# A change to a kernel

A Trainium2 kernel in Tile. Each change is traced through the code before it is run; then its result is given, and at the end why.

## The inputs

From the reference program:

~~~python
kernel_name = 'mk_seq_postln_d1_jaxref_r8_c759ae'
_drawn_inputs = setup_inputs
def setup_inputs(seed: int=0):
    np.random.seed(seed)
    _w = jnp.asarray
    def _L0_attn_setup():
        import jax, jax.numpy as jnp
        import numpy as np
        D_MODEL = 128
        N_HEADS = 16
        WINDOW = 32
        SEQ = 512
        BATCH = 1
        NEG_INF = -1e+30
        key = jax.random.key(seed)
        ks = jax.random.split(key, 5)
        scale = 0.02
        inp = {'x': jax.random.normal(ks[0], (BATCH, SEQ, D_MODEL), jnp.float32)}
        for i, name in enumerate(['Wq', 'Wk', 'Wv', 'Wo']):
            inp[name] = jax.random.normal(ks[1 + i], (D_MODEL, D_MODEL), jnp.float32) * scale
        for name in ['bq', 'bk', 'bv', 'bo']:
            inp[name] = jnp.zeros((D_MODEL,), jnp.float32)
        return inp
    _L0_attn_in = _L0_attn_setup()
    def _L0_ffn_setup():
        import jax, jax.numpy as jnp
        import numpy as np
        B, S, D, E, F, TOP_K = (4, 256, 128, 8, 512, 2)
        key = jax.random.key(seed)
        k0, k1, k2, k3 = jax.random.split(key, 4)
        init = lambda k, shape, fan: (jax.random.normal(k, shape, jnp.float32) / np.sqrt(fan)).astype(jnp.float32)
        return {'x': jax.random.normal(k0, (B, S, D), jnp.float32), 'gate_w': init(k1, (D, E), D), 'w1': init(k2, (E, D, F), D), 'b1': jnp.zeros((E, F), jnp.float32), 'w2': init(k3, (E, F, D), F), 'b2': jnp.zeros((E, D), jnp.float32)}
    _L0_ffn_in = _L0_ffn_setup()
    _d = {'L0_attn_x': _L0_attn_in['x'], 'L0_attn_Wq': _L0_attn_in['Wq'], 'L0_attn_bq': _L0_attn_in['bq'], 'L0_attn_Wk': _L0_attn_in['Wk'], 'L0_attn_bk': _L0_attn_in['bk'], 'L0_attn_Wv': _L0_attn_in['Wv'], 'L0_attn_bv': _L0_attn_in['bv'], 'L0_attn_Wo': _L0_attn_in['Wo'], 'L0_attn_bo': _L0_attn_in['bo'], 'L0_ffn_gate_w': _L0_ffn_in['gate_w'], 'L0_ffn_w1': _L0_ffn_in['w1'], 'L0_ffn_b1': _L0_ffn_in['b1'], 'L0_ffn_w2': _L0_ffn_in['w2'], 'L0_ffn_b2': _L0_ffn_in['b2']}
    _x0 = _d['L0_attn_x']
    _d['L0_attn_x'] = jax.random.normal(jax.random.fold_in(jax.random.key(seed), 1), (32, 256, 128), dtype=_x0.dtype)
    del _x0
    return _d
def setup_inputs(seed=0):
    import zlib
    import numpy as np
    out = dict(_drawn_inputs(seed))
    spreads = {'L0_attn_bq': (0.0, 0.8),
     'L0_attn_bk': (0.0, 0.8),
     'L0_attn_bv': (0.0, 0.1),
     'L0_attn_bo': (0.0, 0.1),
     'L0_ffn_b1': (0.0, 0.1),
     'L0_ffn_b2': (0.0, 0.1)}
    factors = {'L0_attn_Wq': 7.801, 'L0_attn_Wk': 7.443}
    for name, (base, spread) in spreads.items():
        noise = np.random.default_rng([zlib.crc32(name.encode()), seed]).standard_normal(out[name].shape)
        drawn = base * np.exp(spread * noise) if base else spread * noise
        out[name] = jnp.asarray(drawn.astype(out[name].dtype))
    for name, factor in factors.items():
        out[name] = (out[name] * factor).astype(out[name].dtype)
    return out
~~~

## The kernel

This version passes the check below. Parts that the changes do not touch are left out, as marked.

~~~python
import heapq
import math
from contextlib import ExitStack
import concourse.bass as bass
import concourse.tile as tile
from concourse import mybir
from concourse.bass import ts
from concourse.masks import make_identity
from concourse._compat import with_exitstack
F32 = mybir.dt.float32
BF16 = mybir.dt.bfloat16
I32 = mybir.dt.int32
SP = mybir.EngineType.SP
PE = mybir.EngineType.PE
ACT = mybir.EngineType.Activation
DVE = mybir.EngineType.DVE
POOL = mybir.EngineType.Pool
AFTER = mybir.DependencyInfo(mybir.DependencyClass.Sync, mybir.DependencyReason.DATA)
AF = mybir.ActivationFunctionType
ALU = mybir.AluOpType
AX = mybir.AxisListType
PSUM = bass.MemoryType.PSUM
P = 128
TB = 512
NT = TB // P
W = 32
NEG = -1.0e30
EPS = 1e-5
SEGMENTS = (12, 4)
RMAX = 21
UNIT = 8.14
DUE = dict(
# ... lines 33 to 35 left out
    gather=31.35,
# ... lines 37 to 40 left out
    select=2.37,
# ... lines 42 to 48 left out
SWITCH = -0.26
ROUNDS = (1, 2, 3, 4, 5, 6, 7, 8, 9, 10, 11, 12, 13, 14, 15, 16)
ROUND_DUE = 31.65
PACE = dict(
    PE=1.145,
    ACT=1.063,
    DVE=1.282,
    POOL=1.033,
    SP=0.803,
)
ROUND = 1.5 * 2.0**23
def bcast(ap, axis, n):
    ap = ap.unsqueeze(axis)
    shape = list(ap.shape)
    shape[axis] = n
    return ap.to_broadcast(shape)
class Plan:
    LATENCY = {PE: 0.3, ACT: 0.15, DVE: 0.06, POOL: 0.15, SP: 0.05}
    PACE = {PE: PACE["PE"], ACT: PACE["ACT"], DVE: PACE["DVE"], POOL: PACE["POOL"], SP: PACE["SP"]}
    def __init__(self, **units):
        self.free = dict(units)
        self.stages, self.by_key = [], {}
    def add(self, key, costs, run, needs=(), due=0.0, takes=(), gives=(), rest=(), table=None, wait=0.0):
        g = dict(
            key=key, costs=costs, run=run, needs=list(needs), due=due, takes=takes, gives=gives,
            rest=rest,
            table=table, wait=wait, n=len(self.stages), then=[],
        )
        self.stages.append(g)
        self.by_key[key] = g
    def order(self):
# ... lines 80 to 86 left out
        def later(t, what, x):
            nonlocal count
            count += 1
            heapq.heappush(coming, (t, count, what, x))
# ... lines 91 to 93 left out
        while coming:
# ... lines 95 to 112 left out
            for e in engines:
# ... lines 114 to 135 left out
                if g["rest"]:
                    later(now + cost, "rest", g)
                later(now + cost + self.LATENCY[e] + g["wait"], "end", g)
        stuck = {g["key"]: g["takes"] for r in ready.values() for g in r}
        assert len(out) == len(self.stages), (stuck, self.free)
# ... lines 141 to 160 left out
):
    nc = tc.nc
    B, S, D = x.shape
    E, _, F = w1.shape
    H = 16
    HD = D // H
    HG = P // W
    NG = H // HG
    NB = S // W
    NBLK = B * S // TB
    FC = F // P
    DE = D + E
    WC = F + FC * D + FC + D
    SCALE = 1.0 / math.sqrt(HD)
    xf = x.rearrange("b s d -> (b s) d").rearrange("(n j p) d -> n p j d", j=NT, p=P)
    of = out.rearrange("b s d -> (b s) d").rearrange("(n j p) d -> n p j d", j=NT, p=P)
    const = ctx.enter_context(tc.tile_pool(name="const", bufs=1))
    io = ctx.enter_context(tc.tile_pool(name="io", bufs=3))
    p1 = ctx.enter_context(tc.tile_pool(name="p1", bufs=1))
    p2 = ctx.enter_context(tc.tile_pool(name="p2", bufs=2))
    p3 = ctx.enter_context(tc.tile_pool(name="p3", bufs=3))
    small = ctx.enter_context(tc.tile_pool(name="small", bufs=3))
    keep = ctx.enter_context(tc.tile_pool(name="keep", bufs=1))
    wpool = ctx.enter_context(tc.tile_pool(name="wpool", bufs=6))
    dram = ctx.enter_context(tc.tile_pool(name="dram", bufs=1, space=bass.MemoryType.DRAM))
    ps_s = ctx.enter_context(tc.tile_pool(name="ps_s", bufs=1, space=PSUM))
    ps_m = ctx.enter_context(tc.tile_pool(name="ps_m", bufs=1, space=PSUM))
    ps_h = ctx.enter_context(tc.tile_pool(name="ps_h", bufs=2, space=PSUM))
    ps_y = ctx.enter_context(tc.tile_pool(name="ps_y", bufs=1, space=PSUM))
    segs = []
    for n in SEGMENTS:
        R = n * TB // P + 2
        nt = E * R + E
        segs.append(dict(
            first=sum(g["n"] for g in segs), n=n, R=R, nt=nt,
            xs=dram.tile([nt * P, D], F32, name=f"xs_{len(segs)}"),
            ys=dram.tile([nt * P, D], I32, name=f"ys_{len(segs)}"),
            scatters=[], reads=[], writes=[],
        ))
    seg_of = [g for g in segs for _ in range(g["n"])]
    assert len(seg_of) == NBLK
    xt = {}
    def load_x(i):
        xt[i] = io.tile([P, NT, D], F32, tag="x", name=f"x_{i}")
        nc.sync.dma_start(xt[i], xf[i])
    load_x(0)
    NR = E * FC + 4
    rows = const.tile([NR, P], F32, name="rows")
# ... lines 209 to 212 left out
    wq_sb = const.tile([P, D], F32, name="wq_sb")
    wk_sb = const.tile([P, D], F32, name="wk_sb")
    wv_sb = const.tile([P, D], F32, name="wv_sb")
    wog = const.tile([P, DE], F32, name="wog")
    gate_sb = const.tile([P, E], F32, name="gate_sb")
    for t, src in ((wq_sb, Wq), (wk_sb, Wk), (wv_sb, Wv), (wog[:, 0:D], Wo), (gate_sb, gate_w)):
        nc.sync.dma_start(t, src)
    wcat = dram.tile([E, P, WC], F32, name="wcat")
# ... lines 221 to 227 left out
    ident = const.tile([P, DE], F32, name="ident")
    make_identity(nc, ident[:, 0:P])
    idn = ident[:, 0:P]
    qm4 = const.tile([P, NG, HG], F32, name="qm4")
# ... lines 232 to 234 left out
        pattern=[[-W, NG], [-HD, HG]], channel_multiplier=1,
# ... lines 236 to 238 left out
        pattern=[[W, NG], [HD, HG]], channel_multiplier=-1,
    )
    qmask = const.tile([P, HG], F32, name="qmask")
    nc.vector.tensor_reduce(qmask, qm4.rearrange("p g h -> p h g"), AX.X, ALU.add)
    def ps(shape, name):
        return ps_m.tile(shape, F32, tag="m", name=name)
    bias_ps = ps([P, NR], "bias_ps")
    nc.tensor.transpose(bias_ps, rows, idn[:NR, :NR])
    biases = const.tile([P, NR], F32, name="biases")
    nc.vector.tensor_copy(biases, bias_ps)
    nc.scalar.dma_start(
        wcat[:, :, F + FC * D : F + FC * D + FC].rearrange("e p c -> p e c"),
        biases[:, 0 : E * FC].rearrange("p (e c) -> p e c", c=FC),
    )
    bq_c, bk_c, bv_c, bo_c = (biases[:, E * FC + n : E * FC + n + 1] for n in range(4))
    bqm = const.tile([P, HG], F32, name="bqm")
    nc.vector.tensor_scalar(bqm, qmask, bq_c, None, ALU.mult)
    am_f = const.tile([P, NB, 2 * W], F32, name="am_f")
    nc.gpsimd.memset(am_f, 0.0)
# ... lines 258 to 268 left out
    amask = const.tile([P, NB, 2 * W], BF16, name="amask")
    nc.vector.tensor_copy(amask, am_f)
    pick = const.tile([P, HG, W], BF16, name="pick")
    pick_f = const.tile([P, W], F32, name="pick_f")
# ... lines 273 to 276 left out
    ones_bd = const.tile([P, HG, HD], F32, name="ones_bd")
# ... lines 278 to 283 left out
    cen = const.tile([P, P], F32, name="cen")
# ... lines 285 to 291 left out
    woT = const.tile([P, P], F32, name="woT")
# ... lines 293 to 296 left out
    wvg = const.tile([P, DE], F32, name="wvg")
# ... lines 298 to 302 left out
    bb = const.tile([P, 2, P], F32, name="bb")
# ... lines 304 to 306 left out
    nc.tensor.matmul(b_ps, bb[:, 0, :], wog, start=True, stop=False)
    nc.tensor.matmul(b_ps, bb[:, 1, :], ident, start=False, stop=True)
    brow = const.tile([P, DE], F32, name="brow")
    nc.vector.tensor_copy(brow, b_ps)
    rev = const.tile([P, E], F32, name="rev")
    nc.gpsimd.iota(rev, pattern=[[-1, E]], base=E, channel_multiplier=0,
                   allow_small_or_imprecise_dtypes=True)
    cnt_f = const.tile([P, 2, P], F32, name="cnt_f")
    nc.gpsimd.memset(cnt_f, 1.0)
    nc.gpsimd.affine_select(
        out=cnt_f[:, 0, :], in_=cnt_f[:, 0, :], compare_op=ALU.is_gt, fill=0.0, base=0,
        pattern=[[1, P]], channel_multiplier=-1,
    )
    cnt_w = const.tile([P, 2, P], BF16, name="cnt_w")
    nc.vector.tensor_copy(cnt_w, cnt_f)
    tri = const.tile([1, E + 1, E + 1], F32, name="tri")
# ... lines 323 to 325 left out
        pattern=[[1, E + 1], [-1, E + 1]], channel_multiplier=0,
    )
    iota_r = const.tile([1, RMAX], F32, name="iota_r")
    nc.gpsimd.iota(iota_r, pattern=[[1, RMAX]], base=0, channel_multiplier=0,
                   allow_small_or_imprecise_dtypes=True)
    minus_half = const.tile([P, NT], F32, name="minus_half")
    nc.gpsimd.memset(minus_half, -0.5)
    zero_t = const.tile([P, D], F32, name="zero_t")
    nc.gpsimd.memset(zero_t, 0.0)
    v_bds = []
    for n in range(2):
        t = const.tile([P, TB // W, D], F32, name=f"v_bd_{n}")
        nc.gpsimd.memset(t, 0.0)
        v_bds.append(t)
    for g in segs:
        for e in range(E):
            r = (E * g["R"] + e) * P
            nc.sync.dma_start(g["xs"][r : r + P], zero_t)
        base = const.tile([P, E + 1], F32, name=f"base_{g['first']}")
        nc.gpsimd.iota(base, pattern=[[g["R"] * P, E + 1]], base=0, channel_multiplier=0,
                       allow_small_or_imprecise_dtypes=True)
        g["base"] = base
        done = const.tile([1, E + 1], F32, name=f"done_{g['first']}")
        nc.gpsimd.iota(done, pattern=[[g["R"] // 2, E + 1]], base=0, channel_multiplier=0,
                       allow_small_or_imprecise_dtypes=True)
        g["done"] = done
    bank = ps_y.tile([P, 2 * 2 * P], F32, name="bank")
    xT_bank = bank[:, 0 : 2 * P]
    y_bank = bank[:, 2 * P :].rearrange("p (n d) -> p n d", d=D)
    issued = {}
    def apart(engine, dma, others, reason):
        if issued.get(engine) in others:
            engine.nop()
        ins = issued[engine] = dma()
        for o in others:
            tc.declare_no_dep(ins.ins, o.ins, reason=reason)
        return ins
    def after(ins, others, reason):
        for o in others:
            tc.add_manual_dep(ins.ins, o.ins.name, AFTER, reason=reason)
    hush = [None]
    def copy(engine, out, in_):
        nc.scalar.copy(out, in_) if engine is ACT else nc.vector.tensor_copy(out, in_)
    st = [dict() for _ in range(NBLK)]
    def x_transposed(i):
        t = ps([P, TB], f"x_ps_{i}")
        for j in range(NT):
            nc.tensor.transpose(t[:, ts(j, P)], xt[i][:, j, :], idn)
        st[i]["x_ps"] = t
    def x_copied(i, engine):
        st[i]["xT"] = p1.tile([P, TB], F32, tag="xT", name=f"xT_{i}")
        copy(engine, st[i]["xT"], st[i]["x_ps"])
    def project(i):
        d = st[i]
        t = ps_s.tile([P, NG, TB], F32, tag="s", name=f"qkv_ps_{i}")
        nc.tensor.matmul(t[:, 0, :], wq_sb, d["xT"], start=True, stop=True)
        nc.tensor.matmul(t[:, 1, :], wk_sb, d["xT"], start=True, stop=True)
        for j in range(NT):
            nc.tensor.matmul(
                t[:, 2 + j // 2, (j % 2) * DE : (j % 2 + 1) * DE], d["xT"][:, ts(j, P)], wvg,
                start=True, stop=True,
            )
        d["qkv"] = t
    def q_spread(i, h, engine):
        d = st[i]
        if "q_bd" not in d:
            d["q_bd"] = p1.tile([P, TB // W, HG, W], F32, tag="q_bd", name=f"q_bd_{i}")
        out = d["q_bd"][:, :, h, :]
        in_ = d["qkv"][:, 0, :].rearrange("p (n q) -> p n q", q=W)
        bias, scale = bqm[:, h : h + 1], qmask[:, h : h + 1]
        if engine is ACT:
            nc.scalar.activation(out, in_, AF.Identity, bias=bias, scale=scale)
        else:
            nc.vector.tensor_scalar(out, in_, scale, bias, ALU.mult, ALU.add)
    def k_biased(i, engine):
        kT = st[i]["kT"] = p1.tile([P, TB], F32, tag="kT", name=f"kT_{i}")
        in_ = st[i]["qkv"][:, 1, :]
        if engine is ACT:
            nc.scalar.activation(kT, in_, AF.Identity, bias=bk_c)
        else:
            nc.vector.tensor_scalar(kT, in_, bk_c, None, ALU.add)
    def v_copied(i, engine):
        vx = st[i]["vx"] = p1.tile([P, NT, DE], F32, tag="vx", name=f"vx_{i}")
        copy(
            engine, vx.rearrange("p (a b) c -> p a b c", b=2),
            st[i]["qkv"][:, 2:4, 0 : 2 * DE].rearrange("p a (b c) -> p a b c", c=DE),
        )
    def v_out(i):
        vd = st[i]["vd"] = dram.tile([TB, D], F32, name=f"vd_{i}")
        nc.sync.dma_start(vd.rearrange("(j p) c -> p j c", p=P), st[i]["vx"][:, :, 0:D])
    def v_in(i, h):
        nc.sync.dma_start(
            v_bds[i % 2][h * W : (h + 1) * W, :, h * W : (h + 1) * W],
            st[i]["vd"][:, h * W : (h + 1) * W].rearrange("(n k) c -> k n c", k=W),
        )
    def x_bias(i):
        vx = st[i]["vx"]
        xb = p2.tile([P, NT, DE], F32, tag="xb", name=f"xb_{i}")
        nc.gpsimd.tensor_tensor(xb[:, :, 0:D], xt[i], bcast(brow[:, 0:D], 1, NT), ALU.add)
        nc.gpsimd.tensor_tensor(
            xb[:, :, D:DE], vx[:, :, D:DE], bcast(brow[:, D:DE], 1, NT), ALU.add
        )
        st[i]["xb"] = xb
    def scores(i, u):
        d = st[i]
        t = ps_s.tile([P, NG, NB, 2 * W], F32, tag="s", name=f"s_ps_{i}_{u}")
# ... lines 432 to 450 left out
        d["s", u] = p1.tile([P, NG, NB, 2 * W], F32, tag="s", name=f"s_{i}_{u}")
    def greatest(i, u, half):
        d = st[i]
        d["mx", u, half] = small.tile([P, 2 * NB], F32, tag="mx", name=f"mx_{i}_{u}_{half}")
        src = d["s_ps", u][:, 2 * half : 2 * half + 2].rearrange("p g n k -> p (g n) k")
        nc.vector.tensor_reduce(d["mx", u, half], src, AX.X, ALU.max)
    def less_max(i, u, half):
        d = st[i]
        gs = slice(2 * half, 2 * half + 2)
        nc.vector.tensor_tensor(
            d["s", u][:, gs].rearrange("p g n k -> p (g n) k"),
            d["s_ps", u][:, gs].rearrange("p g n k -> p (g n) k"),
            bcast(d["mx", u, half], 2, 2 * W), ALU.subtract,
        )
    def exps(i, u, half):
        s = st[i]["s", u][:, 2 * half : 2 * half + 2].rearrange("p g n k -> p (g n k)")
        nc.scalar.activation(s, s, AF.Exp, scale=SCALE)
    def transposed(i, u, half):
        gs = slice(2 * half, 2 * half + 2)
        if half == 0:
            st[i]["pT", u] = p1.tile([P, NG, NB * 2 * W], F32, tag="pT", name=f"pT_{i}_{u}")
        nc.vector.transpose(
            st[i]["pT", u][:, gs].rearrange("p g k -> p (g k)"),
            st[i]["s", u][:, gs].rearrange("p g n k -> p (g n k)"),
        )
# ... lines 476 to 496 left out
    def inverse(i, u):
        r = p2.tile([P, S], F32, tag="r", name=f"r_{i}_{u}")
        nc.scalar.activation(r, st[i]["a", u][:, 1, :], AF.Ln)
        nc.scalar.activation(r, r, AF.Exp, scale=-1.0)
        st[i]["r", u] = r
    def scaled(i, u):
        aT = p1.tile([P, S], F32, tag="aT", name=f"aT_{i}_{u}")
        nc.vector.tensor_tensor(aT, st[i]["a", u][:, 0, :], st[i]["r", u], ALU.mult)
        st[i]["aT", u] = aT
    def output(i, u):
        d = st[i]
        t = ps([P, 2, DE], f"o_ps_{i}_{u}")
        for j in range(2):
            nc.tensor.matmul(t[:, j, :], d["aT", u][:, ts(j, P)], wog, start=True, stop=True)
        d["o", u] = t
    def residual(i, u):
        d = st[i]
        xr = p2.tile([P, 2, DE], F32, tag="xr", name=f"xr_{i}_{u}")
        nc.vector.tensor_tensor(xr, d["o", u], d["xb"][:, 2 * u : 2 * u + 2], ALU.add)
        d["xr", u] = xr
    def measured(i, u):
        st[i]["mv", u] = moments(st[i]["xr", u], 2, f"a{i}_{u}")
    def moments(src, n, name):
        bn = small.tile([P, n, 6], F32, tag="bn", name=f"bn_{name}")
        mv = small.tile([P, n, 2], F32, tag="mv", name=f"mv_{name}")
        for j in range(n):
            nc.vector.bn_stats(bn[:, j, :], src[:, j, 0:D])
            nc.vector.bn_aggr(mv[:, j, :], bn[:, j, :])
        return mv
    def root(mv, n, name):
        rstd = small.tile([P, n], F32, tag="rstd", name=f"rstd_{name}")
        nc.gpsimd.tensor_scalar(rstd, mv[:, :, 1], EPS, None, ALU.add)
        nc.gpsimd.tensor_tensor(rstd, rstd, minus_half[:, 0:n], ALU.pow)
        return rstd
    def rooted(i, u):
        st[i]["rstd", u] = root(st[i]["mv", u], 2, f"a{i}_{u}")
    def normed(i, u):
        d = st[i]
        if u == 0:
            d["x1"] = keep.tile([P, NT, D], F32, name=f"x1_{i}")
            d["lg"] = small.tile([P, NT, E], F32, tag="lg", name=f"lg_{i}")
        js = slice(2 * u, 2 * u + 2)
        xr, mv, rstd = d["xr", u], d["mv", u], d["rstd", u]
        nmr = small.tile([P, 2], F32, tag="nmr", name=f"nmr_{i}_{u}")
        nc.vector.scalar_tensor_tensor(nmr, mv[:, :, 0], -1.0, rstd, ALU.mult, ALU.mult)
        nc.vector.tensor_tensor(d["lg"][:, js, :], xr[:, :, D:DE], bcast(rstd, 2, E), ALU.mult)
        d["nmr", u] = nmr
    def applied(i, u, engine):
        d = st[i]
        xr, mv, rstd, nmr = (d[k, u] for k in ("xr", "mv", "rstd", "nmr"))
        for j in range(2):
            out, in_ = d["x1"][:, 2 * u + j, :], xr[:, j, 0:D]
            if engine is ACT:
                nc.scalar.activation(
                    out, in_, AF.Identity, bias=nmr[:, j : j + 1], scale=rstd[:, j : j + 1]
                )
            else:
                nc.vector.tensor_scalar(
                    out, in_, mv[:, j, 0:1], rstd[:, j : j + 1], ALU.subtract, ALU.mult
                )
    def tiny(i, shape, tag, dtype=F32):
        return small.tile(shape, dtype, tag=tag, name=f"{tag}_{i}")
    def choose(i):
        d = st[i]
        full = [P, NT, E]
        lg = d["lg"]
        kk = tiny(i, [P, 2, NT, E], "kk")
        def first_of_greatest(vals, n):
            m = tiny(i, [P, NT], f"m{n}")
            nc.vector.tensor_reduce(m, vals, AX.X, ALU.max)
            k = kk[:, n - 1]
            nc.vector.tensor_tensor(k, vals, bcast(m, 2, E), ALU.is_equal)
            nc.vector.tensor_tensor(k, k, bcast(rev, 1, NT), ALU.mult)
            r = tiny(i, [P, NT], f"r{n}")
            nc.vector.tensor_reduce(r, k, AX.X, ALU.max)
            nc.vector.tensor_tensor(k, k, bcast(r, 2, E), ALU.is_equal)
            return m, k
        m1, k1 = first_of_greatest(lg, 1)
        lg2 = tiny(i, full, "lg2")
        nc.vector.scalar_tensor_tensor(lg2, k1, NEG, lg, ALU.mult, ALU.add)
        m2, k2 = first_of_greatest(lg2, 2)
        mb = tiny(i, full, "mb", BF16)
        nc.vector.tensor_tensor(mb, k1, k2, ALU.add)
        gap = tiny(i, [P, NT], "gap")
        nc.vector.tensor_tensor(gap, m1, m2, ALU.subtract)
        d.update(kk=kk, mb=mb, gap=gap)
    def ranks(i):
        mb = st[i]["mb"]
        r_ps = ps([P, NT + 1, E], f"r_ps_{i}")
        nc.tensor.matmul(
            r_ps[:, 0:NT, :], cnt_w[:, 0, :], mb, start=True, stop=False, skip_group_check=True
        )
        for j in range(NT):
            nc.tensor.matmul(
                r_ps[:, j + 1 : NT + 1, :], cnt_w[:, 1, :], bcast(mb[:, j, :], 1, NT - j),
                start=False, stop=(j == NT - 1), skip_group_check=True,
            )
        st[i]["r_ps"] = r_ps
    def place(i):
        d, g = st[i], seg_of[i]
        r_ps, kk, base = d["r_ps"], d["kk"], g["base"]
        pos = tiny(i, [P, NT, E], "pos")
        nc.vector.tensor_tensor(pos, r_ps[:, 0:NT, :], bcast(base[:, 0:E], 1, NT), ALU.add)
        nbase = const.tile([P, E + 1], F32, name=f"base_{i}_next")
        nc.vector.tensor_tensor(nbase[:, 0:E], base[:, 0:E], r_ps[:, NT, :], ALU.add)
        nc.vector.tensor_copy(nbase[:, E : E + 1], base[:, E : E + 1])
        g["base"] = nbase
        nc.vector.tensor_tensor(kk, kk, bcast(pos, 1, 2), ALU.mult)
        rows = keep.tile([P, 2, NT], I32, name=f"rows_{i}")
        with nc.allow_low_precision(reason="whole numbers below 2**24"):
            nc.vector.tensor_reduce(rows, kk, AX.X, ALU.add)
        d["rows"] = rows
    def scatter(i, j, n):
        d, g = st[i], seg_of[i]
        ins = apart(
            nc.gpsimd,
            lambda: nc.gpsimd.indirect_dma_start(
                g["xs"], bass.IndirectOffsetOnAxis(ap=d["rows"][:, n, j : j + 1], axis=0),
                d["x1"][:, j, :], None,
            ),
# ... lines 617 to 621 left out
    def share(i):
        d = st[i]
        th = tiny(i, [P, NT], "th")
        nc.scalar.activation(th, d["gap"], AF.Tanh, scale=0.5)
        d["th"] = th
    def shared(i):
        th = st[i]["th"]
        c = keep.tile([P, NT, 2], F32, name=f"c_{i}")
        nc.vector.tensor_scalar(c[:, :, 0], th, 0.5, 0.5, ALU.mult, ALU.add)
        nc.vector.tensor_scalar(c[:, :, 1], th, -0.5, 0.5, ALU.mult, ALU.add)
        st[i]["c"] = c
    def certain(n):
        return max(0, (n * 2 * TB - E * (2 * P - 1) + 2 * P - 1) // (2 * P))
    def select(i, last):
        d, g = st[i], seg_of[i]
        rows = P if last else 2 * P
# ... lines 638 to 659 left out
        G = tiny(i, [1, RMAX, E], "G")[:, 0:m, :]
# ... lines 661 to 673 left out
        if last:
            tail = tiny(i, [1, E], "tail", I32)
            nc.vector.tensor_copy(tail, g["base"][0:1, 0:E])
            for e in range(E):
                r = nc.values_load(
                    tail[0:1, e : e + 1], engines=[SP], min_val=0, max_val=(g["nt"] - 1) * P,
                    skip_runtime_bounds_check_because="counts of a segment's tokens bound it",
                )
                ins = apart(
                    nc.sync, lambda: nc.sync.dma_start(g["xs"][bass.ds(r, P), :], zero_t),
                    g["scatters"] + g["reads"], "rows after all tokens of the expert",
                )
                g["scatters"] = g["scatters"] + [ins]
            d["scattered"] = g["scatters"]
        else:
# ... lines 689 to 692 left out
            nd = const.tile(row, F32, name=f"done_{i}_next")
            nc.vector.tensor_tensor(nd, dn, g["done"], ALU.add)
            g["done"] = nd
    def fetch(p, n):
        i, g, sel = p["i"], seg_of[p["i"]], st[p["i"]]["sel"][p["k"] == 1]
        r, k = p["rs"][n], p["k"]
        if n == 0:
            p["xg"] = p3.tile([P, 2, D], F32, tag="xg", name=f"xg_{p['name']}")
        e = nc.values_load(
            sel[0:1, 0, r : r + 1], engines=[SP], min_val=0, max_val=E - 1,
            skip_runtime_bounds_check_because="at most seven comparisons are summed",
        )
        w = wpool.tile([P, WC], F32, tag="w", name=f"w_{p['name']}_{n}")
# ... lines 706 to 714 left out
        ins = apart(
            nc.sync,
            lambda: nc.sync.dma_start(
                p["xg"][:, n * k : (n + 1) * k, :], src.rearrange("o p k d -> (o p) k d")
            ),
            [o for o in g["scatters"] if o not in known], "later tokens",
# ... lines 721 to 723 left out
    def rows_transposed(p):
        t = xT_bank
        for n in range(p["nt"]):
            nc.tensor.transpose(t[:, ts(n, P)], p["xg"][:, n, :], idn)
    def rows_copied(p, engine):
        p["xT"] = p3.tile([P, 2 * P], F32, tag="xTm", name=f"xTm_{p['name']}")
        copy(engine, p["xT"][:, 0 : p["nt"] * P], xT_bank[:, 0 : p["nt"] * P])
    def up(p, half):
        h_ps = ps_h.tile([P, 2, 2 * P], F32, tag="h", name=f"h_ps_{p['name']}_{half}")
# ... lines 733 to 736 left out
                nc.tensor.matmul(h_ps[:, c, :], p["ws"][0][:, f], p["xT"], start=True, stop=True)
# ... lines 738 to 743 left out
    def gelu(p, half):
        if half == 0:
            p["h"] = p2.tile([P, FC, 2 * P], F32, tag="h", name=f"h_{p['name']}")
        for c in range(2):
            b = F + FC * D + 2 * half + c
            if p["k"] == 2:
                parts = [(slice(0, 2 * P), p["ws"][0])]
            else:
                parts = [(slice(n * P, (n + 1) * P), p["ws"][n]) for n in range(p["nt"])]
# ... lines 753 to 757 left out
    def down(p):
        y_ps = y_bank
        for n in range(p["nt"]):
            for c in range(FC):
                nc.tensor.matmul(
                    y_ps[:, n, :], p["h"][:, c, ts(n, P)],
                    p["ws"][n][:, F + c * D : F + (c + 1) * D],
                    start=(c == 0), stop=(c == FC - 1),
                )
        p["y_ps"] = y_ps
    def finish_pair(p):
        g = seg_of[p["i"]]
        y = p2.tile([P, 2, D], F32, tag="y", name=f"y_{p['name']}")
        if p["k"] == 2:
            nc.vector.tensor_tensor(
                y, p["y_ps"], bcast(p["ws"][0][:, WC - D : WC], 1, 2), ALU.add
            )
        else:
            for n in range(p["nt"]):
                nc.vector.tensor_tensor(
                    y[:, n, :], p["y_ps"][:, n, :], p["ws"][n][:, WC - D : WC], ALU.add
                )
        p["y"] = y
    def stored(p, n):
        g, k = seg_of[p["i"]], p["k"]
        dst = g["ys"].rearrange("(t k p) d -> t p k d", k=k, p=P)[bass.ds(p["ids"][n], 1)]
        ins = apart(
            nc.sync,
            lambda: nc.sync.dma_start(
                dst.rearrange("o p k d -> (o p) k d"),
                p["y"][:, n * k : (n + 1) * k, :].bitcast(I32),
            ),
            g["writes"], "tiles of their own",
        )
        g["writes"].append(ins)
    def gather(i, j, n):
        d, g = st[i], seg_of[i]
        if (j, n) == (0, 0):
            d["yg"] = p2.tile([P, NT, 2, D], F32, tag="yg", name=f"yg_{i}")
        ins = nc.gpsimd.indirect_dma_start(
            d["yg"][:, j, n, :].bitcast(I32), None, g["ys"],
            bass.IndirectOffsetOnAxis(ap=d["rows"][:, n, j : j + 1], axis=0),
        )
        issued[nc.gpsimd] = ins
        after(ins, g["writes"] + hush, "rows of all tiles; not during small matmuls")
    def weigh(i, engine):
        d = st[i]
        flat = d["yg"].rearrange("p j n d -> p (j n) d")
        eng = nc.gpsimd if engine is POOL else nc.vector
        eng.tensor_tensor(flat, flat, bcast(d["c"].rearrange("p j n -> p (j n)"), 2, D), ALU.mult)
    def summed(i, engine):
        d = st[i]
        acc = d["acc"] = p2.tile([P, NT, D], F32, tag="acc", name=f"acc_{i}")
        eng = nc.gpsimd if engine is POOL else nc.vector
        eng.tensor_tensor(acc, d["yg"][:, :, 0, :], d["yg"][:, :, 1, :], ALU.add)
    def last_moments(i):
        d = st[i]
        nc.vector.tensor_tensor(d["acc"], d["acc"], d["x1"], ALU.add)
        d["mvf"] = moments(d["acc"], NT, f"f{i}")
    def last_root(i):
        st[i]["rstdf"] = root(st[i]["mvf"], NT, f"f{i}")
    def last_bias(i):
        d = st[i]
        nmr = d["nmrf"] = small.tile([P, NT], F32, tag="nmrf", name=f"nmrf_{i}")
        nc.vector.scalar_tensor_tensor(
            nmr, d["mvf"][:, :, 0], -1.0, d["rstdf"], ALU.mult, ALU.mult
        )
    def conclude(i, j, engine):
        d = st[i]
        if "out" not in d:
            d["out"] = io.tile([P, NT, D], F32, tag="o", name=f"o_{i}", bufs=2)
# ... lines 829 to 837 left out
    def put_out(i):
        nc.sync.dma_start(of[i], st[i]["out"])
    plan = Plan(
        s=1, m=1, h=2, xT_bank=1, y_bank=1,
        quiet=1,
        x=2, xT=1, q_bd=1, kT=1, vx=1, v_bd=2, xb=2, sc=1, pT=1, r=2, aT=1, xr=2,
        w=6, xg=3, xTm=3, hs=2, y=2, yg=2, acc=2, o=2,
    )
    add = plan.add
    for i in range(NBLK):
        t = 2 * UNIT * i
        g = seg_of[i]
        if i:
            add(("load_x", i), {SP: 0.39}, lambda i=i: load_x(i), due=t - 60, takes=("x",), wait=2.5)
        tp = t + DUE["project"]
        add(("x_transposed", i), {PE: 0.66}, lambda i=i: x_transposed(i),
# ... lines 854 to 869 left out
        add(("spread", i), {SP: 0.0}, None, parts, tp, (), ("s",))
        add(("v_out", i), {SP: 0.38}, lambda i=i: v_out(i), [("v", i)], tp, wait=2.2)
        for h in range(HG):
            add(("v_in", i, h), {SP: 0.48}, lambda i=i, h=h: v_in(i, h), [("v_out", i)], tp,
                ("v_bd",) if h == 0 else (), wait=2.2)
            if h:
                plan.by_key["v_in", i, h]["needs"].append(("v_in", i, 0))
        add(("x_bias", i), {POOL: 1.5}, lambda i=i: x_bias(i), [("v", i)], tp + 4, ("xb",), ("vx", "x"))
        plan.by_key["x_bias", i]["needs"].append(("v_out", i))
        for u in range(2):
# ... lines 880 to 908 left out
            add(("applied", *k), {ACT: 0.6, DVE: 0.7}, lambda e, k=k: applied(*k, e),
                [("normed", *k)], tw, (), ("xr",))
        td = tw + DUE["choose"]
        add(("choose", i), {DVE: 2.3}, lambda i=i: choose(i), [("normed", i, 0), ("normed", i, 1)], td)
        add(("ranks", i), {PE: 0.2}, lambda i=i: ranks(i), [("choose", i)], td, ("m",))
        add(("place", i), {DVE: 1.0}, lambda i=i: place(i),
            [("ranks", i)] + [("place", i - 1)] * (i > 0), td, (), ("m",))
        add(("share", i), {ACT: 0.2}, lambda i=i: share(i), [("choose", i)], td + 10, table="gelu")
        add(("shared", i), {DVE: 0.32}, lambda i=i: shared(i), [("share", i)], td + 10)
        for j in range(NT):
            for n in range(2):
                add(("scatter", i, j, n), {POOL: 1.26}, lambda i=i, j=j, n=n: scatter(i, j, n),
                    [("place", i), ("applied", i, j // 2)], td + DUE["scatter"],
                    ("quiet",), rest=("quiet",), wait=1.8)
    pairs, taken = [], {}
    for i in range(NBLK):
# ... lines 925 to 929 left out
        rest = 2 * TB // P * n + E - 1 - 2 * certain(n) if end else 0
        assert max(m, rest) <= RMAX
        st[i].update(m={False: m, True: rest}, sel={})
# ... lines 933 to 943 left out
        for n, (rs, k) in enumerate(rounds):
# ... lines 945 to 947 left out
    before = None
    for p in pairs:
        i, k, nt, name = p["i"], p["k"], p["nt"], p["name"]
        due = p["due"] + DUE["pair"]
        prev = lambda what: [(what, before["name"])] if before else []
# ... lines 953 to 957 left out
        fetched = []
        for n in range(len(p["rs"])):
            first = [("fetch", before["name"], len(before["rs"]) - 1)] if before and n == 0 else fetched[-1:]
            add(("fetch", name, n), {SP: 1.35}, lambda p=p, n=n: fetch(p, n),
                [("select", i, k == 1)] + scattered + first, due + DUE["fetch"],
                ("w", "xg") if n == 0 else ("w",), wait=3.5)
            fetched.append(("fetch", name, n))
        add(("rows_transposed", name), {PE: 0.33 * full}, lambda p=p: rows_transposed(p),
            fetched + prev("rows_transposed"), due, ("xT_bank",), ("xg",))
        add(("rows_copied", name), {ACT: 0.37, DVE: 0.42}, lambda e, p=p: rows_copied(p, e),
            [("rows_transposed", name)], due, ("xTm",), ("xT_bank",))
        for half in range(2):
            last = [("up", name, 0)] if half else [(("up", before["name"], 1))] if before else []
# ... lines 971 to 976 left out
        dd = due + DUE["down"]
        add(("down", name), {PE: 1.8 * full}, lambda p=p: down(p),
            [("gelu", name, 0), ("gelu", name, 1)] + prev("down"), dd, ("y_bank",), ("hs",))
        add(("finish", name), {DVE: 0.42 if k == 2 else 0.57 * full}, lambda p=p: finish_pair(p),
            [("down", name)], dd, ("y",), ("y_bank",) + ("w",) * len(p["rs"]))
        for n in range(len(p["rs"])):
            add(("stored", name, n), {SP: 0.36}, lambda p=p, n=n: stored(p, n),
                [("finish", name)], dd, (), ("y",) if n + 1 == len(p["rs"]) else (), wait=2.2)
            if n:
                plan.by_key["stored", name, n]["needs"].append(("stored", name, n - 1))
        before = p
    for i in range(NBLK):
        g = seg_of[i]
        wrote = [
            ("stored", p["name"], n) for p in pairs if seg_of[p["i"]] is g for n in range(len(p["rs"]))
        ]
        t = 2 * UNIT * (g["first"] + g["n"] + i - g["first"]) + DUE["gather"]
        for n in range(2 * NT):
            add(("gather", i, n), {POOL: 1.26}, lambda i=i, n=n: gather(i, n // 2, n % 2),
                wrote + [("gather", i, 0)] * (n > 0) + [("gather", i - 1, 7)] * (i > 0 and n == 0),
                t, ("yg", "quiet") if n == 0 else ("quiet",), rest=("quiet",), wait=1.8)
        tf = t + DUE["final"]
        add(("weigh", i), {POOL: 1.9, DVE: 1.25}, lambda e, i=i: weigh(i, e),
            [("gather", i, n) for n in range(2 * NT)] + [("shared", i)], tf)
        add(("summed", i), {POOL: 1.27, DVE: 0.68}, lambda e, i=i: summed(i, e), [("weigh", i)], tf,
            ("acc",), ("yg",))
        add(("last_moments", i), {DVE: 2.5}, lambda i=i: last_moments(i), [("summed", i)], tf)
        add(("last_root", i), {POOL: 1.31}, lambda i=i: last_root(i), [("last_moments", i)], tf)
# ... lines 1005 to 1010 left out
        add(("put_out", i), {SP: 0.39}, lambda i=i: put_out(i), [("conclude", i, j) for j in range(NT)],
            tf, (), ("o", "acc"), wait=2.2)
    table = None
    with tc.manual_schedule():
# ... lines 1015 to 1021 left out
_INS = [
# ... lines 1023 to 1026 left out
def kernel(**inputs):
# ... lines 1028 to 1034 left out
    for name in _INS:
# ... lines 1036 to 1038 left out
        args.append(nc.dram_tensor(f"in_{name}_dram", a.shape, dt, kind="ExternalInput").ap())
    shape = tuple(inputs["L0_attn_x"].shape)
    args.append(nc.dram_tensor("out_0_dram", shape, _mybir.dt.float32, kind="ExternalOutput").ap())
# ... lines 1042 to 1046 left out
~~~

## The check

Each version is built for the chip and then run in the instruction-level simulator with its race detector on. The run must end, and the outputs must be finite and agree with the reference within bounds. A version can fail by a data race, a semaphore race, a deadlock, NaN or inf, wrong values, a read of memory that it has not written, or a refusal by the build. The simulator fills memory that was never written with NaN and refuses most reads of bytes that still belong to an earlier tile. Tile gives a tile its slot at its first write; tiles of one tag take their slots in the order in which the code first writes them, while other ready work may be reordered; a deadlock over slots is found when the kernel is built.

## Change 1, to the kernel above

~~~diff
--- before.py
+++ after.py
@@ -38,6 +38,7 @@
     project=-21.43,
     x=-14.85,
     final=20.0,
+    back=0.0,
     select=2.37,
     choose=1.49,
     then=4.12,
@@ -170,7 +171,9 @@
     NBLK = B * S // TB
     FC = F // P
     DE = D + E
-    WC = F + FC * D + FC + D
+    DR = D + 2
+    WB = F + FC * D
+    WC = WB + FC + 1 + D
     SCALE = 1.0 / math.sqrt(HD)
     xf = x.rearrange("b s d -> (b s) d").rearrange("(n j p) d -> n p j d", j=NT, p=P)
     of = out.rearrange("b s d -> (b s) d").rearrange("(n j p) d -> n p j d", j=NT, p=P)
@@ -193,8 +196,8 @@
         nt = E * R + E
         segs.append(dict(
             first=sum(g["n"] for g in segs), n=n, R=R, nt=nt,
-            xs=dram.tile([nt * P, D], F32, name=f"xs_{len(segs)}"),
-            ys=dram.tile([nt * P, D], I32, name=f"ys_{len(segs)}"),
+            xs=dram.tile([nt * P, DR], F32, name=f"xs_{len(segs)}"),
+            ys=dram.tile([2 * n * TB + 2 * P, D], F32, name=f"ys_{len(segs)}"),
             scatters=[], reads=[], writes=[],
         ))
     seg_of = [g for g in segs for _ in range(g["n"])]
@@ -246,10 +249,15 @@
     nc.tensor.transpose(bias_ps, rows, idn[:NR, :NR])
     biases = const.tile([P, NR], F32, name="biases")
     nc.vector.tensor_copy(biases, bias_ps)
-    nc.scalar.dma_start(
-        wcat[:, :, F + FC * D : F + FC * D + FC].rearrange("e p c -> p e c"),
-        biases[:, 0 : E * FC].rearrange("p (e c) -> p e c", c=FC),
+    rev = const.tile([P, E], F32, name="rev")
+    nc.gpsimd.iota(rev, pattern=[[-1, E]], base=E, channel_multiplier=0,
+                   allow_small_or_imprecise_dtypes=True)
+    b1r = const.tile([P, E, FC + 1], F32, name="b1r")
+    nc.vector.tensor_copy(
+        b1r[:, :, 0:FC], biases[:, 0 : E * FC].rearrange("p (e c) -> p e c", c=FC)
     )
+    nc.vector.tensor_copy(b1r[:, :, FC], rev)
+    nc.scalar.dma_start(wcat[:, :, WB : WB + FC + 1].rearrange("e p c -> p e c"), b1r)
     bq_c, bk_c, bv_c, bo_c = (biases[:, E * FC + n : E * FC + n + 1] for n in range(4))
     bqm = const.tile([P, HG], F32, name="bqm")
     nc.vector.tensor_scalar(bqm, qmask, bq_c, None, ALU.mult)
@@ -308,9 +316,6 @@
     nc.tensor.matmul(b_ps, bb[:, 1, :], ident, start=False, stop=True)
     brow = const.tile([P, DE], F32, name="brow")
     nc.vector.tensor_copy(brow, b_ps)
-    rev = const.tile([P, E], F32, name="rev")
-    nc.gpsimd.iota(rev, pattern=[[-1, E]], base=E, channel_multiplier=0,
-                   allow_small_or_imprecise_dtypes=True)
     cnt_f = const.tile([P, 2, P], F32, name="cnt_f")
     nc.gpsimd.memset(cnt_f, 1.0)
     nc.gpsimd.affine_select(
@@ -330,8 +335,12 @@
                    allow_small_or_imprecise_dtypes=True)
     minus_half = const.tile([P, NT], F32, name="minus_half")
     nc.gpsimd.memset(minus_half, -0.5)
-    zero_t = const.tile([P, D], F32, name="zero_t")
-    nc.gpsimd.memset(zero_t, 0.0)
+    blank = {}
+    for n in sorted(set(SEGMENTS)):
+        t = blank[n] = const.tile([P, DR], F32, name=f"blank_{n}")
+        nc.gpsimd.memset(t, 0.0)
+        nc.gpsimd.iota(t[:, D : D + 1], pattern=[[0, 1]], base=2 * n * TB, channel_multiplier=2,
+                       allow_small_or_imprecise_dtypes=True)
     v_bds = []
     for n in range(2):
         t = const.tile([P, TB // W, D], F32, name=f"v_bd_{n}")
@@ -340,7 +349,7 @@
     for g in segs:
         for e in range(E):
             r = (E * g["R"] + e) * P
-            nc.sync.dma_start(g["xs"][r : r + P], zero_t)
+            nc.sync.dma_start(g["xs"][r : r + P], blank[g["n"]])
         base = const.tile([P, E + 1], F32, name=f"base_{g['first']}")
         nc.gpsimd.iota(base, pattern=[[g["R"] * P, E + 1]], base=0, channel_multiplier=0,
                        allow_small_or_imprecise_dtypes=True)
@@ -530,10 +539,16 @@
         return rstd
     def rooted(i, u):
         st[i]["rstd", u] = root(st[i]["mv", u], 2, f"a{i}_{u}")
+    def numbered(i):
+        d, g = st[i], seg_of[i]
+        d["x1"] = keep.tile([P, NT, DR], F32, name=f"x1_{i}")
+        nc.gpsimd.iota(
+            d["x1"][:, :, D], pattern=[[2 * P, NT]], base=2 * TB * (i - g["first"]),
+            channel_multiplier=2, allow_small_or_imprecise_dtypes=True,
+        )
     def normed(i, u):
         d = st[i]
         if u == 0:
-            d["x1"] = keep.tile([P, NT, D], F32, name=f"x1_{i}")
             d["lg"] = small.tile([P, NT, E], F32, tag="lg", name=f"lg_{i}")
         js = slice(2 * u, 2 * u + 2)
         xr, mv, rstd = d["xr", u], d["mv", u], d["rstd", u]
@@ -545,7 +560,7 @@
         d = st[i]
         xr, mv, rstd, nmr = (d[k, u] for k in ("xr", "mv", "rstd", "nmr"))
         for j in range(2):
-            out, in_ = d["x1"][:, 2 * u + j, :], xr[:, j, 0:D]
+            out, in_ = d["x1"][:, 2 * u + j, 0:D], xr[:, j, 0:D]
             if engine is ACT:
                 nc.scalar.activation(
                     out, in_, AF.Identity, bias=nmr[:, j : j + 1], scale=rstd[:, j : j + 1]
@@ -567,7 +582,7 @@
             k = kk[:, n - 1]
             nc.vector.tensor_tensor(k, vals, bcast(m, 2, E), ALU.is_equal)
             nc.vector.tensor_tensor(k, k, bcast(rev, 1, NT), ALU.mult)
-            r = tiny(i, [P, NT], f"r{n}")
+            r = d["x1"][:, :, D + 1] if n == 1 else tiny(i, [P, NT], f"r{n}")
             nc.vector.tensor_reduce(r, k, AX.X, ALU.max)
             nc.vector.tensor_tensor(k, k, bcast(r, 2, E), ALU.is_equal)
             return m, k
@@ -680,7 +695,7 @@
                     skip_runtime_bounds_check_because="counts of a segment's tokens bound it",
                 )
                 ins = apart(
-                    nc.sync, lambda: nc.sync.dma_start(g["xs"][bass.ds(r, P), :], zero_t),
+                    nc.sync, lambda: nc.sync.dma_start(g["xs"][bass.ds(r, P), :], blank[g["n"]]),
                     g["scatters"] + g["reads"], "rows after all tokens of the expert",
                 )
                 g["scatters"] = g["scatters"] + [ins]
@@ -697,7 +712,7 @@
         i, g, sel = p["i"], seg_of[p["i"]], st[p["i"]]["sel"][p["k"] == 1]
         r, k = p["rs"][n], p["k"]
         if n == 0:
-            p["xg"] = p3.tile([P, 2, D], F32, tag="xg", name=f"xg_{p['name']}")
+            p["xg"] = p3.tile([P, 2, DR], F32, tag="xg", name=f"xg_{p['name']}", bufs=4)
         e = nc.values_load(
             sel[0:1, 0, r : r + 1], engines=[SP], min_val=0, max_val=E - 1,
             skip_runtime_bounds_check_because="at most seven comparisons are summed",
@@ -724,7 +739,7 @@
     def rows_transposed(p):
         t = xT_bank
         for n in range(p["nt"]):
-            nc.tensor.transpose(t[:, ts(n, P)], p["xg"][:, n, :], idn)
+            nc.tensor.transpose(t[:, ts(n, P)], p["xg"][:, n, 0:D], idn)
     def rows_copied(p, engine):
         p["xT"] = p3.tile([P, 2 * P], F32, tag="xTm", name=f"xTm_{p['name']}")
         copy(engine, p["xT"][:, 0 : p["nt"] * P], xT_bank[:, 0 : p["nt"] * P])
@@ -745,7 +760,7 @@
         if half == 0:
             p["h"] = p2.tile([P, FC, 2 * P], F32, tag="h", name=f"h_{p['name']}")
         for c in range(2):
-            b = F + FC * D + 2 * half + c
+            b = WB + 2 * half + c
             if p["k"] == 2:
                 parts = [(slice(0, 2 * P), p["ws"][0])]
             else:
@@ -767,7 +782,7 @@
         p["y_ps"] = y_ps
     def finish_pair(p):
         g = seg_of[p["i"]]
-        y = p2.tile([P, 2, D], F32, tag="y", name=f"y_{p['name']}")
+        y = p3.tile([P, 2, D], F32, tag="y", name=f"y_{p['name']}")
         if p["k"] == 2:
             nc.vector.tensor_tensor(
                 y, p["y_ps"], bcast(p["ws"][0][:, WC - D : WC], 1, 2), ALU.add
@@ -778,28 +793,37 @@
                     y[:, n, :], p["y_ps"][:, n, :], p["ws"][n][:, WC - D : WC], ALU.add
                 )
         p["y"] = y
-    def stored(p, n):
-        g, k = seg_of[p["i"]], p["k"]
-        dst = g["ys"].rearrange("(t k p) d -> t p k d", k=k, p=P)[bass.ds(p["ids"][n], 1)]
+    def numbers(p):
+        p["to"] = p3.tile([P, 2], I32, tag="to", name=f"to_{p['name']}")
+        n = 0
+        for w in p["ws"][:: p["k"]]:
+            ns = slice(n, n + p["k"])
+            nc.vector.scalar_tensor_tensor(
+                p["to"][:, ns], p["xg"][:, ns, D + 1], w[:, WB + FC : WB + FC + 1],
+                p["xg"][:, ns, D], ALU.not_equal, ALU.add,
+            )
+            n += p["k"]
+    def returned(p, n):
+        g = seg_of[p["i"]]
         ins = apart(
-            nc.sync,
-            lambda: nc.sync.dma_start(
-                dst.rearrange("o p k d -> (o p) k d"),
-                p["y"][:, n * k : (n + 1) * k, :].bitcast(I32),
+            nc.gpsimd,
+            lambda: nc.gpsimd.indirect_dma_start(
+                g["ys"], bass.IndirectOffsetOnAxis(ap=p["to"][:, n : n + 1], axis=0),
+                p["y"][:, n, :], None, bounds_check=2 * g["n"] * TB - 1, oob_is_err=False,
             ),
-            g["writes"], "tiles of their own",
-        )
+            g["writes"], "rows of their own",
+        )
+        after(ins, hush, "not during small matmuls")
         g["writes"].append(ins)
-    def gather(i, j, n):
+    def collect(i):
         d, g = st[i], seg_of[i]
-        if (j, n) == (0, 0):
-            d["yg"] = p2.tile([P, NT, 2, D], F32, tag="yg", name=f"yg_{i}")
-        ins = nc.gpsimd.indirect_dma_start(
-            d["yg"][:, j, n, :].bitcast(I32), None, g["ys"],
-            bass.IndirectOffsetOnAxis(ap=d["rows"][:, n, j : j + 1], axis=0),
-        )
-        issued[nc.gpsimd] = ins
-        after(ins, g["writes"] + hush, "rows of all tiles; not during small matmuls")
+        d["yg"] = p2.tile([P, NT, 2, D], F32, tag="yg", name=f"yg_{i}")
+        r = 2 * TB * (i - g["first"])
+        ins = nc.sync.dma_start(
+            d["yg"].rearrange("p j n d -> p j (n d)"),
+            g["ys"][r : r + 2 * TB].rearrange("(j p n) d -> p j (n d)", p=P, n=2),
+        )
+        after(ins, g["writes"], "results of all tiles")
     def weigh(i, engine):
         d = st[i]
         flat = d["yg"].rearrange("p j n d -> p (j n) d")
@@ -812,7 +836,7 @@
         eng.tensor_tensor(acc, d["yg"][:, :, 0, :], d["yg"][:, :, 1, :], ALU.add)
     def last_moments(i):
         d = st[i]
-        nc.vector.tensor_tensor(d["acc"], d["acc"], d["x1"], ALU.add)
+        nc.vector.tensor_tensor(d["acc"], d["acc"], d["x1"][:, :, 0:D], ALU.add)
         d["mvf"] = moments(d["acc"], NT, f"f{i}")
     def last_root(i):
         st[i]["rstdf"] = root(st[i]["mvf"], NT, f"f{i}")
@@ -841,7 +865,7 @@
         s=1, m=1, h=2, xT_bank=1, y_bank=1,
         quiet=1,
         x=2, xT=1, q_bd=1, kT=1, vx=1, v_bd=2, xb=2, sc=1, pT=1, r=2, aT=1, xr=2,
-        w=6, xg=3, xTm=3, hs=2, y=2, yg=2, acc=2, o=2,
+        w=6, xg=4, xTm=3, hs=2, y=3, yg=2, acc=2, o=2,
     )
     add = plan.add
     for i in range(NBLK):
@@ -909,6 +933,8 @@
             add(("applied", *k), {ACT: 0.6, DVE: 0.7}, lambda e, k=k: applied(*k, e),
                 [("normed", *k)], tw, (), ("xr",))
         td = tw + DUE["choose"]
+        add(("numbered", i), {POOL: 0.3}, lambda i=i: numbered(i), [("residual", i, 0)], tw)
+        plan.by_key["normed", i, 0]["needs"].append(("numbered", i))
         add(("choose", i), {DVE: 2.3}, lambda i=i: choose(i), [("normed", i, 0), ("normed", i, 1)], td)
         add(("ranks", i), {PE: 0.2}, lambda i=i: ranks(i), [("choose", i)], td, ("m",))
         add(("place", i), {DVE: 1.0}, lambda i=i: place(i),
@@ -963,7 +989,7 @@
                 ("w", "xg") if n == 0 else ("w",), wait=3.5)
             fetched.append(("fetch", name, n))
         add(("rows_transposed", name), {PE: 0.33 * full}, lambda p=p: rows_transposed(p),
-            fetched + prev("rows_transposed"), due, ("xT_bank",), ("xg",))
+            fetched + prev("rows_transposed"), due, ("xT_bank",))
         add(("rows_copied", name), {ACT: 0.37, DVE: 0.42}, lambda e, p=p: rows_copied(p, e),
             [("rows_transposed", name)], due, ("xTm",), ("xT_bank",))
         for half in range(2):
@@ -979,25 +1005,24 @@
             [("gelu", name, 0), ("gelu", name, 1)] + prev("down"), dd, ("y_bank",), ("hs",))
         add(("finish", name), {DVE: 0.42 if k == 2 else 0.57 * full}, lambda p=p: finish_pair(p),
             [("down", name)], dd, ("y",), ("y_bank",) + ("w",) * len(p["rs"]))
-        for n in range(len(p["rs"])):
-            add(("stored", name, n), {SP: 0.36}, lambda p=p, n=n: stored(p, n),
-                [("finish", name)], dd, (), ("y",) if n + 1 == len(p["rs"]) else (), wait=2.2)
-            if n:
-                plan.by_key["stored", name, n]["needs"].append(("stored", name, n - 1))
+        add(("numbers", name), {DVE: 0.17 * len(p["rs"])}, lambda p=p: numbers(p),
+            [("rows_transposed", name)], dd, (), ("xg",))
+        for n in range(nt):
+            add(("returned", name, n), {POOL: 1.26}, lambda p=p, n=n: returned(p, n),
+                [("finish", name), ("numbers", name)] + [("returned", name, 0)] * n,
+                dd + DUE["back"], ("quiet",), ("y",) if n + 1 == nt else (), rest=("quiet",),
+                wait=1.8)
         before = p
     for i in range(NBLK):
         g = seg_of[i]
         wrote = [
-            ("stored", p["name"], n) for p in pairs if seg_of[p["i"]] is g for n in range(len(p["rs"]))
+            ("returned", p["name"], n) for p in pairs if seg_of[p["i"]] is g for n in range(p["nt"])
         ]
         t = 2 * UNIT * (g["first"] + g["n"] + i - g["first"]) + DUE["gather"]
-        for n in range(2 * NT):
-            add(("gather", i, n), {POOL: 1.26}, lambda i=i, n=n: gather(i, n // 2, n % 2),
-                wrote + [("gather", i, 0)] * (n > 0) + [("gather", i - 1, 7)] * (i > 0 and n == 0),
-                t, ("yg", "quiet") if n == 0 else ("quiet",), rest=("quiet",), wait=1.8)
+        add(("collect", i), {SP: 0.39}, lambda i=i: collect(i), wrote, t, ("yg",), wait=3.0)
         tf = t + DUE["final"]
         add(("weigh", i), {POOL: 1.9, DVE: 1.25}, lambda e, i=i: weigh(i, e),
-            [("gather", i, n) for n in range(2 * NT)] + [("shared", i)], tf)
+            [("collect", i), ("shared", i)], tf)
         add(("summed", i), {POOL: 1.27, DVE: 0.68}, lambda e, i=i: summed(i, e), [("weigh", i)], tf,
             ("acc",), ("yg",))
         add(("last_moments", i), {DVE: 2.5}, lambda i=i: last_moments(i), [("summed", i)], tf)
~~~

### Trace

1. Hunks in order.
- `DUE` gains `back=0.0`.
- `DR = D + 2` = 130, `WB` = 512 + 4·128 = 1024, `WC` = 1024 + 4 + 1 + 128 = 1157.
- `xs` rows are 130 wide; `ys` becomes F32 `[2·n·TB + 2P, D]`.
- `rev` moves up; `b1r` [P, 8, 5] goes to `wcat[:, :, 1024:1029]`.
- `zero_t` becomes `blank[n]` [P, 130], with an iota in column 128.
- Both zero-fill DMAs use `blank`.
- `numbered` allocates `x1` [P, 4, 130] and writes column 128; `applied` writes `0:D`.
- `choose` writes `r1` into `x1[:, :, 129]`.
- `xg` is 130 wide with `bufs=4`; the transpose reads `0:D`.
- `gelu` uses `WB`; `y` moves to `p3`.
- New `numbers` (tag `to`), `returned` (indirect scatter into `ys`) and `collect` (plain DMA); `stored` and `gather` are removed.
- Plan: `xg=4`, `y=3`, new stages; `xg` is given back by `numbers`.

2. Layout of `wcat`. Columns 0:1024 are w1 and w2, 1024:1028 are b1, 1028 is `rev`, and `WC - D : WC` = 1029:1157 is b2. `gelu` reads b = 1024..1027. `numbers` reads `w[:, WB + FC : WB + FC + 1]` = 1028, which holds 8 − e for expert e. The DMAs that fill w1, w2 and b2 (lines 221 to 227) are left out. `rev` is written by iota before `tensor_copy(b1r[:, :, FC], rev)`.

3. Writers of `x1` before the scatter reads all 130 columns.
- Columns 0:128 come from `applied`.
- Column 128 comes from `numbered`, which `normed(i,0)` needs.
- Column 129 comes from `choose`, which needs both `normed`.
- `scatter` needs `place` (after `choose`) and `applied(i, j//2)`.
- Does `applied(i,1)` find `d["x1"]`? It needs `normed(i,1)`, which follows the u=1 chain. No printed line links that chain to `numbered`; lines 880 to 908 are left out. The passing code had the same dependence on u=0 for `d["lg"]`, allocated only `if u == 0`, so `normed(i,1)` is traced after `normed(i,0)` and hence after `numbered`.

4. Values. Column 128 = 2·TB·(i − first) + 256j + 2p. For block 0 this runs 0..1022; for the last block of segment 0 (i=11) it is 11264 + 768 + 254 = 12286. Column 129: `k` holds `rev` at the maxima and `r` = max, which is 8 − e1. `to` = (col129 ≠ rev[e]) + col128, so the first choice goes to 2t and the second to 2t+1. `collect` reads row r + (j·128 + p)·2 + n, which matches, and `c[:, :, 0]` is the weight of the first choice. Blank rows give 12288 + 2p + 1, since col129 = 0 differs from every `rev`. These exceed `bounds_check` = 12287, and the largest, 12543, is still below the 12544 rows of `ys`. Every row 0..12287 is written once, because each token has two distinct experts, and those rows are all that `collect` reads.

5. The loop in `numbers`. For k=2, `ns` = 0:2 and `ws[::2]` gives `ws[0]` (one fetch, both tiles). For k=1 each `ws[n]` gives one column, and `returned` reads only n < nt. The pointer scalar is F32 in SBUF at partition 0, like both tensor inputs. The values are whole numbers below 2^24 written to I32. The instruction has no accumulator output, unlike the `tensor_reduce` in `place` that needs `allow_low_precision`. Whether the builder objects to the I32 output, the Trainium skill does not say.

6. Repeated scatter indices. The Trainium skill's page "DMA: Bandwidth & Descriptors" requires unique destination indices within one DMA. Within a tile, real rows have distinct tokens and blank rows have distinct p. Across DMAs, blank rows repeat: several experts' tail tiles carry the same 12288 + 2p + 1, and `apart` declares no dependency among `g["writes"]`. They are dropped by `bounds_check` with `oob_is_err=False`, so no byte is written twice. Do rows past an expert's count hold a next expert's tokens? Each region has R·128 rows with R = 50 for n = 12, two tiles above the worst count, so the 128-row blank fits. A tail tile of the `last` round starts below the count and ends inside the blank. Tile selection in `select` is left out.

7. Slot accounting for tag `w` (`wpool`, 6 slots, plan `w=6`). `finish` gives `("w",) * len(p["rs"])`. Before the change its readers were `up`, `gelu`, `down` and `finish`, all at or before `finish`. `numbers` now also reads `w`, but it needs only `rows_transposed`, has due `dd`, and gives only `xg`. Is `numbers` ordered before the plan frees `w`?
- `numbers` is ready once `rows_transposed` ends. `finish` is ready only after `rows_copied`, two `up`, two `gelu` and `down`, several units later.
- Both are on DVE with equal due `dd`; `finish` has the lower `n`. If both were ready together, `finish` could win a tie.
- That needs DVE busy with earlier-due work for the whole gap. The selection lines of `order` (95 to 135) are left out.
- If `finish` went first, a later `fetch` could take the freed unit and allocate a seventh `w` tile in trace order before `numbers`. Under Tile that fetch waits on SP for the release after `numbers`. `numbers` on DVE depends only on `xg` and `w` of its own pair, already fetched, so the cycle needs a DVE instruction ahead of `numbers` to wait on that SP fetch. With `numbers` at the same due right after `finish`, it likely precedes the later pairs' DVE work that waits on that fetch. No cycle follows from the printed lines.

8. Tag `to` (`p3`, 3 slots) has no unit in the plan. Writer: `numbers` (DVE). Last reader: `returned(name, nt−1)` (Pool), which needs `finish` of that pair. Can a fourth `to` be written in DVE order before the first is released?
- `numbers(p)` is ready as soon as `rows_transposed(p)` ends.
- `rows_transposed(p)` takes `xT_bank`, given by `rows_copied(p−1)`, which takes `xTm` (3 units). The giver of `xTm` is in lines 971 to 976 (the `up` stages), left out.
- With `xTm=3`, pairs A, B and C are copied while `up(A)` is pending, so `rows_transposed(D)` can run. `numbers` A, B, C, D can therefore all be ready before `finish(A)`.
- If DVE order is numbers A, B, C, D, then finish A: `numbers(D)` waits for a `to` slot, which needs `returned(A)`, which needs `finish(A)`, queued behind `numbers(D)` on DVE under `tc.manual_schedule()`. That is a cycle.
- Is the run-ahead reachable? `w=6` with k=2 uses one unit per pair, so up to six pairs are in flight. `xg=4` is freed by `numbers` itself, so it does not limit. `rows_transposed` costs 0.33 on PE against 1.8 for `down` plus the `up` stages.
- On PE, `rows_transposed(D)` has a later due than `up(A)`, but it runs whenever `up(A)` and `down(A)` wait on `gelu` on ACT. After a `select` releases many pairs at once, PE transposes A, B, C in the gaps. D follows once `rows_copied(C)` ends, and `up(A)` frees `xTm` well before `finish(A)`, so E can follow too.
- `numbers` at 0.17 is taken whenever DVE is free. A lead of three pairs over `finish` is therefore likely in the tail rounds, where attention no longer fills the engines. The plan counts no `to` unit to stop it.

9. Remaining places. `y` has 3 slots with `y=3`, given by the last `returned`. `collect` waits on all `g["writes"]` through `after`; it drops the `hush` wait, and the `gather` chain between blocks is gone. `yg=2` still bounds it. `issued[nc.gpsimd]` is kept by `apart`. SBUF growth: `w` +24 B, `x1` +512 B, `xg` +1088 B, `y` +1 KiB, `blank` +528 B, about 3 KiB; the total cannot be formed.

10. Weighing. Indices and first writes close in steps 3 to 6. The open fault is the untracked tag `to`: three slots, a writer that can run four pairs ahead of `finish` on the same DVE queue, and a release that depends on `finish`. It depends on the planned order, which is partly left out, but it would be met at build, before any race check on `ys`. Second rank goes to a race report on the dropped blank rows, third to a refusal of the I32 output. The forecast is a deadlock over `to` slots.

Verdict before the run: it deadlocks (chance of passing: 42 in 100).

### Result

The version deadlocked.

~~~text
DeadlockException: Deadlock detected!
Tile to_2_2_3_1974 (needed by I-1975, InstTensorScalarPtr from kernel.py::801) is waiting for a slot of tag 'to' of pool 'p3' (bufs=3); all of that tag's slots are held by to_2_2_0_1899, to_2_2_1_1970, to_2_2_2_1972.
If the tiles on a line above must be live at the same time, raise bufs= for their tag or give some of them another tag.
  line 1067, in kernel: with _tile.TileContext(nc) as tc:
~~~

## Trying a fix

Step 8: `to_2_2_3` waits in `numbers` while `to_2_2_0` to `to_2_2_2` fill the three slots of `p3`. The plan must count `to` from `numbers` to the last `returned`. Ordering `numbers` by pair and before `finish` also closes step 7's early release of `w`.

~~~diff
--- before.py
+++ after.py
@@ -866,5 +866,5 @@
         quiet=1,
         x=2, xT=1, q_bd=1, kT=1, vx=1, v_bd=2, xb=2, sc=1, pT=1, r=2, aT=1, xr=2,
-        w=6, xg=4, xTm=3, hs=2, y=3, yg=2, acc=2, o=2,
+        w=6, xg=4, xTm=3, hs=2, y=3, to=3, yg=2, acc=2, o=2,
     )
     add = plan.add
@@ -1005,11 +1005,11 @@
             [("gelu", name, 0), ("gelu", name, 1)] + prev("down"), dd, ("y_bank",), ("hs",))
         add(("finish", name), {DVE: 0.42 if k == 2 else 0.57 * full}, lambda p=p: finish_pair(p),
-            [("down", name)], dd, ("y",), ("y_bank",) + ("w",) * len(p["rs"]))
+            [("down", name), ("numbers", name)], dd, ("y",), ("y_bank",) + ("w",) * len(p["rs"]))
         add(("numbers", name), {DVE: 0.17 * len(p["rs"])}, lambda p=p: numbers(p),
-            [("rows_transposed", name)], dd, (), ("xg",))
+            [("rows_transposed", name)] + prev("numbers"), dd, ("to",), ("xg",))
         for n in range(nt):
             add(("returned", name, n), {POOL: 1.26}, lambda p=p, n=n: returned(p, n),
                 [("finish", name), ("numbers", name)] + [("returned", name, 0)] * n,
-                dd + DUE["back"], ("quiet",), ("y",) if n + 1 == nt else (), rest=("quiet",),
+                dd + DUE["back"], ("quiet",), ("y", "to") if n + 1 == nt else (), rest=("quiet",),
                 wait=1.8)
         before = p
~~~

The fourth `numbers` is now planned only after a `returned` has given back one of three `to` units, so the DVE queue cannot run ahead of its slots. The order by pair keeps a later pair from taking the unit that an earlier `finish` needs. No memory is added. The new order could still expose another slot cycle, and a race report on the scatter into `ys` or an SBUF total too large may have been hidden. Chance of passing: 77 in 100.

The patched version passed the check.

The run confirms that the build no longer stops over `to` and that the check passes; the patched version was not run on a chip. The patch cures the fault for the check. It gives up running `numbers` more than three pairs ahead of the last `returned`, or after its own `finish`. No run tested the order by pair or the new need of `finish` alone, so neither is proven necessary. The lines of `order` that take and give back units are partly left out, so how the plan enforces `to=3` is inferred from the printed lines and the pass.

## Why change 1 failed

A slot returns only after its tile's last reader, and under `tc.manual_schedule()` the vector queue keeps the plan's order. Under `tc.manual_schedule()`, which keeps the planned order on DVE at the build, writers placed ahead of the `finish` on which that reader depends must therefore find enough slots, and nothing in the plan of change 1 kept them to three. The passing kernel has no tag `to`; there `y` was bounded by `y=2`, taken by `finish` and given by `stored`.

On a chip. The build stops while the instructions are being ordered, so no program exists and nothing reaches a chip.

The trace in hindsight. Step 8 decided it. Its "likely in the tail rounds" seems to miss the place: the names in the message seem to be the pairs of block 2, an early round. Step 7 is false where it says that `numbers` "depends only on `xg` and `w` of its own pair"; it also needs a slot of `to`. The sizes listed in step 9 recount, before padding, as 24 + 512 + 1088 + 1024 + 528 = 3176 B, but the list leaves out `b1r` (160 B more), `to` (24 B more) and the tag `r1`, which the change removes (48 B less). Steps 7 and 8 rested on left-out lines of `order` and of the `up` stages; step 3 on left-out stage needs. The patched version puts the `w` read of `numbers` before the `finish` that gives `w` back, leaves the blank rows and the I32 output unchanged, and passes, which settles those two doubts for the check only.

To carry over. When a change adds a tagged tile to a kernel whose own plan fixes the issue order, check that the plan counts that tag, taken by the writing stage and given by the last reader, with units no more than `bufs`. Otherwise count how many writers can run ahead of the stage that the release depends on.
